# A change to a kernel

A Trainium2 kernel in raw Bass. Each change is traced through the code before it is run; then its result is given, and at the end why.

## The inputs

From the reference program:

~~~python
kernel_name = 'mk_cond_seq_d4_seqx_r4_7ec04a'
~~~

The reference program's inputs, by name, type and shape:

~~~text
x: float32 [4, 512, 256]
condB_gatescore: float32 [4]
itok_B_0_15: int32 [4]
itok_B_0_7: int32 [4]
itok_B_34_63: int32 [4]
fside_Bx16xSxS_0: float32 [4, 16, 512, 512]
mask_Bx1xSxS_bk0: bool [4, 1, 512, 512]
L0_cond_Wq: float32 [256, 256]
L0_cond_bq: float32 [256]
L0_cond_Wk: float32 [256, 256]
L0_cond_bk: float32 [256]
L0_cond_Wv: float32 [256, 256]
L0_cond_bv: float32 [256]
L0_cond_Wo: float32 [256, 256]
L0_cond_bo: float32 [256]
L0_cond_W1: float32 [256, 1024]
L0_cond_b1: float32 [1024]
L0_cond_W2: float32 [1024, 256]
L0_cond_b2: float32 [256]
L0_cond_gamma1: float32 [256]
L0_cond_beta1: float32 [256]
L0_cond_gamma2: float32 [256]
L0_cond_beta2: float32 [256]
L1_cond_down_W: float32 [64, 256]
L1_cond_down_b: float32 [64]
L1_cond_up_W: float32 [256, 64]
L1_cond_up_b: float32 [256]
L1_cond_expert_W: float32 [16, 64, 64]
L1_cond_expert_b: float32 [16, 64]
L1_cond_domain_emb: float32 [16, 64]
L1_cond_ln_gamma: float32 [256]
L1_cond_ln_beta: float32 [256]
L2_cond_Wi: float32 [8, 256, 1024]
L2_cond_bi: float32 [8, 1024]
L2_cond_Wo: float32 [8, 1024, 256]
L2_cond_bo: float32 [8, 256]
L2_cond_gamma: float32 [8, 256]
L2_cond_beta: float32 [8, 256]
L3_cond_W_ada: float32 [256, 512]
L3_cond_b_ada: float32 [512]
L3_cond_Wq: float32 [256, 256]
L3_cond_bq: float32 [256]
L3_cond_Wk: float32 [256, 256]
L3_cond_bk: float32 [256]
L3_cond_Wv: float32 [256, 256]
L3_cond_bv: float32 [256]
L3_cond_Wo: float32 [256, 256]
L3_cond_bo: float32 [256]
L3_cond_W1: float32 [256, 1024]
L3_cond_b1: float32 [1024]
L3_cond_W2: float32 [1024, 256]
L3_cond_b2: float32 [256]
L3_cond_g2: float32 [256]
L3_cond_beta2: float32 [256]
~~~

## The kernel

This version passes the check below. Parts that the changes do not touch are left out, as marked.

~~~python
from contextlib import ExitStack
import concourse.bass as bass
from concourse import mybir
P = 128
B, S, D, F = 4, 512, 256, 1024
H, DH = 16, 16
NT = S // P
ND = D // P
NF = F // P
A = 64
E16, E8 = 16, 8
GH = 4
HH = H // 2
UNITS = H * NT
QUADS = UNITS // GH
BATCH = 4 * GH
BATCHES = UNITS // BATCH
PT_RING = 8
ROW_RING = 32
BIAS_RING = 6
NEG = -1e30
# ... lines 22 to 27 stand in the diff
F32 = mybir.dt.float32
BF16 = mybir.dt.bfloat16
I32 = mybir.dt.int32
U8 = mybir.dt.uint8
TWO_PI = 6.283185307179586
PI_HI = 6.28125
PI_MID = round((TWO_PI - PI_HI) * 2 ** 23) / 2 ** 23
PI_LO = TWO_PI - PI_HI - PI_MID
PI_LIMIT = 3.1415925
ROUND = 12582912.0
RSQRT_MAGIC = 1597463007.0
ATTENTIONS = [(0, 0), (1, 0), (2, 0), (0, 1), (3, 0), (1, 1), (2, 1), (3, 1)]
ATT = {sl: a for a, sl in enumerate(ATTENTIONS)}
# ... lines 41 to 54 left out
def at(tick, engine, step, *args):
    EVENTS.append((tick, engine, step, args))
# ... lines 57 to 69 left out
    if k == 6:
        at(t + 6, "p", "res_l3", s)
def plan_turn(t, s, k):
# ... lines 73 to 82 stand in the diff
            at(u + 3, "a", "mid", s, l, i)
            at(u + 4, "v", "lo", s, l, i)
            at(u + 4, "sp", "parts", s, l, i)
    at(t + 2, "pe", "v", s, l, 0)
    at(t + 3, "v", "v", s, l, 0)
    at(t + 4, "pe", "v", s, l, 1)
    at(t + 5, "v", "v", s, l, 1)
def plan_ffn(t, s, f):
# ... lines 91 to 93 left out
    for i in range(NT):
        at(t + 9 + i, "pe", "ff_out", s, f, i)
    at(t + 11, "v", "ff_add", s, f, 0)
    at(t + 13, "v", "ff_add", s, f, 1)
def plan_out(t, s, l):
# ... lines 99 to 107 stand in the diff
    t += 17
    at(t, "pe", "turn_expert", s)
    plan_turn(t, s, 2)
    at(t + 1, "v", "expert", s)
    at(t + 3, "pe", "down", s)
    at(t + 3, "a", "down", s)
    at(t + 5, "pe", "expert", s)
# ... lines 115 to 122 left out
def qkv3(t, s):
    plan_turn(t, s, 4)
    plan_qkv(t + 3, s, 1)
def block3(t, s):
    plan_turn(t, s, 5)
    plan_ffn(t + 3, s, 2)
# ... lines 129 to 137 stand in the diff
    [(11, qkv3, 1), (12, norm(6), 0), (23, block2, 2), (40, block3, 0), (41, norm(4), 2), (48, norm(5), 2)],
    [(11, qkv3, 2), (12, norm(1), 3), (23, block0, 3), (48, norm(3), 3), (55, block2, 3)],
    [(9, norm(4), 3), (16, norm(5), 3), (23, norm(6), 1), (24, qkv3, 3), (36, block3, 1)],
    [(9, norm(6), 2), (15, block3, 2)],
    [(9, norm(6), 3), (15, block3, 3)],
]
# ... lines 144 to 155 stand in the diff
for _a, _stages in enumerate(BESIDE):
    if _a:
        plan_out(UNITS * _a + OUTPUT_AT[_a], *ATTENTIONS[_a - 1])
    for _t, _plan, _s in _stages:
        _plan(UNITS * _a + _t, _s)
# ... lines 161 to 164 left out
def plan_loads():
    ffns = sorted((first_tick("pe", "hidden", s, f), s, f) for s in range(B) for f in range(3))
    for n, (_, s, f) in enumerate(ffns):
        if n:
            _, s0, f0 = ffns[n - 1]
# ... lines 170 to 185 left out
    for t, e, step, args in EVENTS:
# ... lines 187 to 193 left out
    for _, _, k in found:
# ... lines 195 to 208 left out
def copy_sides():
    load = {}
    for t, e, step, _ in EVENTS:
# ... lines 212 to 215 left out
    for U in range(ALL_UNITS):
# ... lines 217 to 221 left out
        side = a < v
        if side:
            a += 0.5 + 1.4 * n
        else:
            v += 0.8 + 1.5 * n
        sides.append(side)
# ... lines 228 to 234 stand in the diff
BIAS_PAIRS = UNITS // 2 * len(BIASED)
def build(nc, T, out):
    with ExitStack() as ctx:
        def sb(name, shape, dt=F32):
            return ctx.enter_context(nc.sbuf_tensor(name, shape, dt))
        def sem(name):
            return ctx.enter_context(nc.semaphore(name))
        ident = sb("ident", [P, P])
        causal = sb("causal", [P, P], BF16)
        identb = sb("identb", [P, P], BF16)
        wq = [sb(f"wq{l}", [P, ND, D]) for l in range(2)]
# ... lines 246 to 248 left out
        bqk = [sb(f"bqk{l}", [P, 4]) for l in range(2)]
# ... lines 250 to 266 left out
        idx = sb("idx", [1, 2 * B], I32)
# ... lines 268 to 271 left out
        qs = sb("qs", [P, H, S], BF16)
        ks = sb("ks", [P, H, S], BF16)
        va = [sb(f"va{i}", [P, NT, HH, 3, DH]) for i in range(2)]
        pT = sb("pT", [P, PT_RING, NT, P])
        gT = sb("gT", [P, NF, S])
        bias = sb("bias", [P, BIAS_RING, 2, S])
# ... lines 278 to 284 left out
        spread = sb("spread", [P, 2 * P])
        ctxn = sb("ctxn", [P, ND, S])
        parts = [gT[:, 0:6, :].rearrange("p n t -> p (n t)").bitcast(BF16)[:, 3 * S * i:3 * S * (i + 1)]
# ... lines 288 to 295 left out
        scratch = bias[:].rearrange("p r h k -> p (r h) k")
        w_ada = scratch[:, 0:2, :]
        b_ada = scratch[0:B, 2, :]
# ... lines 299 to 314 stand in the diff
        setup_a = sem("setup_a")
        setup_t = sem("setup_t")
        ada_out = sem("ada_out")
        x_in = [sem(f"x_in{s}") for s in range(B)]
# ... lines 319 to 335 left out
        lo_done = sem("lo_done")
        parts_out = [sem(f"parts_out{i}") for i in range(4)]
        stack_in = [sem(f"stack_in{i}") for i in range(2)]
# ... lines 339 to 365 left out
        def unit(U):
            a, u = divmod(U, UNITS)
            l = ATTENTIONS[a][1]
            c, t, e, j = u // (2 * NT * GH), u // (2 * GH) % NT, u // GH % 2, u % GH
            return a, l, c, t, e, j, HH * c + 2 * j + e, (t + 1) * P if l == 0 else S
        def bias_pair(U):
            return (BIASED[U // UNITS] * UNITS + U % UNITS) // 2
# ... lines 373 to 378 stand in the diff
            for _, _, step, args in sorted((t, i, st, a) for i, (t, e, st, a) in enumerate(EVENTS)
                                           if e == "p" and st.startswith("res")):
                total += NT * (2 if step == "res_l0" else 1)
                if step == name and args[0] == s:
                    return total
        def load_bias(eng, n):
            a = [x for x in BIASED if BIASED[x] == n // (UNITS // 2)][0]
            _, _, _, t, _, _, hd, _ = unit(UNITS * a + n % (UNITS // 2) * 2)
            src = T["fside_Bx16xSxS_0"][ATTENTIONS[a][0], hd:hd + 3:2, t * P:(t + 1) * P, :]
            eng.dma_start(bias[:, n % BIAS_RING, :, :], src.rearrange("h p k -> p h k")).then_inc(bias_in[n % BIAS_RING], 16)
        def stack(eng, s, l, c):
            a, hs = ATT[s, l], slice(c * HH, (c + 1) * HH)
            eng.wait_ge(parts_out[2 * c], 16 * PARTS_Q * (a + 1))
# ... lines 392 to 403 stand in the diff
            sp.dma_start(norm_w[0][:, 0:2], T["L0_cond_gamma1"].rearrange("(c p) -> p c", p=P)).then_inc(load_a, 16)
            sp.dma_start(norm_w[0][:, 2:4], T["L0_cond_beta1"].rearrange("(c p) -> p c", p=P)).then_inc(load_a, 16)
            sp.dma_start(wq[0][:], T["L0_cond_Wq"].rearrange("(c p) n -> p c n", p=P)).then_inc(load_a, 16)
            sp.dma_start(wk[0][:], T["L0_cond_Wk"].rearrange("(c p) n -> p c n", p=P)).then_inc(load_a, 16)
            for c in range(2):
                sp.dma_start(bqk[0][:, 2 * c:2 * c + 1], T["L0_cond_bq"][c * P:(c + 1) * P].unsqueeze(1)).then_inc(load_a, 16)
# ... lines 410 to 417 stand in the diff
                if f == 1:
                    e8 = sp.value_load(idx[0:1, B + s:B + s + 1], min_val=0, max_val=E8 - 1)
                    return T["L2_cond_Wi" if part == 1 else "L2_cond_Wo"][bass.ds(e8, 1)].rearrange("a d f -> (a d) f")
# ... lines 421 to 431 left out
            def parts_to_dram(s, l, i):
                a, c, is_k = ATT[s, l], i // 2, i % 2
                hs = slice(c * HH, (c + 1) * HH)
                if a:
                    sp.wait_ge(stack_in[c], 96 * a)
                sp.wait_ge(lo_done, 4 * a + i + 1)
                dram, n = (k_dram, PARTS_K) if is_k else (q_dram, PARTS_Q)
                for j in range(n):
                    sp.dma_start(dram[hs, j].rearrange("h d t -> h (d t)"),
# ... lines 441 to 446 stand in the diff
                if s:
                    sp.wait_ge(ad_act, 2 * s)
                e16 = sp.value_load(idx[0:1, s:s + 1], min_val=0, max_val=E16 - 1)
# ... lines 450 to 452 left out
            def rows(s):
# ... lines 454 to 458 left out
                e8 = sp.value_load(idx[0:1, B + s:B + s + 1], min_val=0, max_val=E8 - 1)
                sp.dma_start(b1[1][:], T["L2_cond_bi"][bass.ds(e8, 1)].rearrange("a (j p) -> p (a j)", p=P)).then_inc(rows_in, 16)
                for j, name in enumerate(["L2_cond_bo", "L2_cond_gamma", "L2_cond_beta"]):
                    sp.dma_start(l2row[:, j, :], T[name][bass.ds(e8, 1)].rearrange("a d -> (a d)").partition_broadcast(P)).then_inc(rows_in, 16)
                sp.dma_start(ada[:], ada_dram[s].partition_broadcast(P)).then_inc(rows_in, 16)
# ... lines 464 to 470 stand in the diff
                    sp.wait_ge(pt_psum, V + 1)
                    load_bias(sp, bias_pair(V) + BIAS_RING)
# ... lines 473 to 475 left out
        def _(pool):
            n_const = [0]
            def const(ins):
                n_const[0] += 1
                ins.then_inc(consts, 1)
                pool.wait_ge(consts, n_const[0])
            const(pool.memset(ident[:], 0.0))
            const(pool.affine_select(out=ident[:], in_=ident[:], compare_op=ALU.not_equal, fill=1.0, base=0,
                                     pattern=[[-1, P]], channel_multiplier=1))
# ... lines 485 to 500 stand in the diff
            late(b_ada, T["L3_cond_b_ada"].partition_broadcast(B))
            late(down_raw, T["L1_cond_down_W"])
            late(up_raw, T["L1_cond_up_W"].rearrange("(c p) a -> p c a", p=P))
            late(up_t[A:A + 1, :], T["L1_cond_up_b"].unsqueeze(0))
            late(down_b[:], T["L1_cond_down_b"].unsqueeze(1))
            late(gate[:], T["condB_gatescore"].partition_broadcast(P))
# ... lines 507 to 516 left out
            late(ln1[:, 1, :], T["L1_cond_ln_beta"].partition_broadcast(P))
            late(wq[1][:], T["L3_cond_Wq"].rearrange("(c p) n -> p c n", p=P))
            late(wk[1][:], T["L3_cond_Wk"].rearrange("(c p) n -> p c n", p=P))
            late(wv[1][:], T["L3_cond_Wv"].rearrange("(c p) n -> p c n", p=P))
            for c in range(2):
                late(bqk[1][:, 2 * c:2 * c + 1], T["L3_cond_bq"][c * P:(c + 1) * P].unsqueeze(1))
# ... lines 523 to 534 stand in the diff
            def res(ins):
                pooled[0] += 1
                ins.then_inc(res_pool, 1)
# ... lines 538 to 561 left out
            def mask_term(m):
                pool.wait_ge(mask_in[m % 2], 16 * (m // 2 + 1))
                for keys in (slice(0, PIECE), slice(PIECE, S)):
                    pool.tensor_scalar(negmask[:, m % NT, keys], maskraw[:, m % 2, keys], NEG, None, ALU.mult).then_inc(mask_neg, 1)
# ... lines 566 to 568 left out
            def mask_pair(n, t):
                pool.wait_ge(bias_in[n % BIAS_RING], 16 * (n // BIAS_RING + 1))
                for i in range(PIECES):
                    keys = slice(i % 2 * PIECE, (i % 2 + 1) * PIECE)
                    b_n = bias[:, n % BIAS_RING, i // 2, keys]
                    pool.tensor_tensor(b_n, b_n, negmask[:, t, keys], ALU.add).then_inc(masked, 1)
# ... lines 575 to 578 left out
            for U in range(FIRST, LAST + 1):
                V = U + MASK_AHEAD
# ... lines 581 to 588 left out
        def _(act):
# ... lines 590 to 600 left out
            def copy(U):
# ... lines 602 to 605 left out
                act.activation(pT[:, U % PT_RING, 0:n // P, :],
                               turn_bank[U % 2][:, 0:n].rearrange("p (k q) -> p k q", q=P),
                               ACT.Identity).then_inc(pt_a, 1)
            def spread_copy(p):
# ... lines 610 to 612 left out
                act.activation(spread[:], ctx_bank[:, 2 * P:4 * P], ACT.Identity).then_inc(spread_done, 1)
            def feature_half(s, k):
                act.wait_ge(t_psum, TURN[s, k] + 1)
                w = {0: 0, 1: 1, 5: 2}.get(k)
                if w is None:
                    act.activation(hT[:, 0, :], dense_bank[0][:], ACT.Identity).then_inc(hT_a, 1)
                else:
                    act.activation(hT[:, 0, :], dense_bank[0][:], ACT.Identity, scale=norm_w[w][:, 0:1],
                                   bias=norm_w[w][:, 2:3]).then_inc(hT_a, 1)
            def hi(s, l, i):
# ... lines 623 to 626 left out
                act.activation(parts[i][:, 0, :], dense_bank[QK_BANK[i]][:], ACT.Identity,
                               bias=bqk[l][:, i:i + 1]).then_inc(hi_done, 1)
            def mid(s, l, i):
                act.wait_ge(rest_done, 4 * ATT[s, l] + i + 1)
                act.activation(parts[i][:, 1, :], rest[i % 2], ACT.Identity).then_inc(mid_done, 1)
            def gelu(s, f, j):
# ... lines 633 to 639 left out
                act.activation(gT[:, j, :], dense_bank[FF_BANK[j]][:], ACT.Gelu_apprx_sigmoid if f == 2 else ACT.Gelu,
                               bias=b1[f][:, j:j + 1]).then_inc(g_done, 1)
            def down(s):
                act.wait_ge(ad_psum, 5 * ADAPT[s] + 2)
                act.activation(aT, dense_bank[0][0:A, :], ACT.Gelu, bias=down_b[:]).then_inc(ad_act, 1)
            def expert(s):
                act.wait_ge(ad_psum, 5 * ADAPT[s] + 3)
                act.wait_ge(ad_wt, 2 * ADAPT[s] + 2)
                act.activation(eT[0:A, :], dense_bank[1][0:A, :], ACT.Identity, bias=exp_b[:, 2:3]).then_inc(ad_act, 1)
# ... lines 649 to 662 stand in the diff
                V = U - ACT_LAG
                if 0 <= V < ALL_UNITS and ON_ACT[V]:
                    copy(V)
                if 0 <= U < ALL_UNITS:
                    exponentials(U)
                V = U - SPREAD_COPY_AT
                if 0 <= V < ALL_UNITS and V % BATCH == 0:
# ... lines 670 to 676 stand in the diff
        @block.vector
        def _(v):
            n_setup = [0]
            def step(ins):
                n_setup[0] += 1
                ins.then_inc(setup_v, 1)
                v.wait_ge(setup_v, n_setup[0])
            count = [0]
            def link(ins):
# ... lines 686 to 716 stand in the diff
                step(v.reciprocal(sin_t[:, 20:22, :], sin_t[:, 18:20, :]))
                step(v.tensor_tensor(sin_t[:, 22:24, :], sin_t[:, 20:22, :], sin_t[:, 14:16, :], ALU.mult))
                assert n_setup[0] == SETUP_SILU
            def setup_weights():
                v.wait_ge(setup_t, 3)
                step(v.tensor_tensor(ada4, dense_bank[0][0:B, :], b_ada, ALU.add))
# ... lines 723 to 736 left out
            def rsqrt(s, k, i):
                var, bits, guess, sq = nwt[:, 0, :], nwt[:, 1, :], rstd[:], nwt[:, 2, :]
                v.wait_ge(vec, chain[0] if i else count[0])
                if i == 0:
                    for t in range(NT):
                        count[0] += 1
                        ins = v.bn_aggr(mv[:, t, :], stats[:, t, :])
                        if t < NT - 1:
                            ins.then_inc(vec, 1)
                elif i == 1:
                    ins = v.tensor_scalar(var, mv[:, :, 1], 1e-12 if k == 4 else 1e-5, None, ALU.add)
                elif i == 2:
                    ins = v.tensor_scalar(bits.bitcast(I32), var.bitcast(I32), 1, None, ALU.logical_shift_right)
                elif i == 3:
                    ins = v.tensor_scalar(guess.bitcast(I32), bits.bitcast(I32), -1.0, RSQRT_MAGIC, ALU.mult, ALU.add)
                elif i % 3 == 1:
                    ins = v.tensor_tensor(sq, guess, guess, ALU.mult)
# ... lines 754 to 759 left out
                ins.then_inc(vec, 1)
# ... lines 761 to 840 left out
            def expert(s):
                v.wait_ge(ad_psum, 5 * ADAPT[s] + 1)
                v.tensor_copy(exp_wt[:], dense_bank[2][0:A, 0:A]).then_inc(ad_wt, 1)
                v.wait_ge(expert_in, 16 * EXPERT_LOADS * (s + 1))
                v.tensor_tensor(exp_b[:, 2:3], exp_b[:, 0:1], exp_b[:, 1:2], ALU.add).then_inc(ad_wt, 1)
            def up_add(s, i):
                v.wait_ge(ad_psum, 5 * ADAPT[s] + 4 + i)
                tt = slice(2 * i, 2 * i + 2)
                v.tensor_tensor(xy[s][:, tt, :], pairs(dense_bank[UP_BANK[i]]), xy[s][:, tt, :], ALU.add).then_inc(up_done, 1)
                v.wait_ge(up_done, 2 * ADAPT[s] + i + 1)
            def maxima(U):
                a, l, c, t, e, j, hd, n = unit(U)
                m = mrow[:, U % ROW_RING:U % ROW_RING + 1]
                if l == 0:
                    v.wait_ge(s_psum, U + 1)
                    v.tensor_reduce(m, score_bank[U % 2][:, 0:n], AX_X, ALU.max, negate=True).then_inc(max_done, 1)
                else:
# ... lines 858 to 860 left out
                    v.tensor_tensor_reduce(out=prob_of(U), in0=score_bank[U % 2][:], in1=prob_of(U), scale=-1.0,
                                           scalar=3e38, op0=ALU.add, op1=ALU.min, accum_out=m).then_inc(max_done, 1)
            def copy(U):
                a, l, c, t, e, j, hd, n = unit(U)
# ... lines 865 to 867 left out
                v.tensor_copy(pT[:, U % PT_RING, 0:n // P, :],
                              turn_bank[U % 2][:, 0:n].rearrange("p (k q) -> p k q", q=P)).then_inc(pt_v, 1)
            def invert(p):
# ... lines 871 to 876 left out
                v.tensor_copy(rwide[:].rearrange("p t (h r) -> p (t h) r", r=DH),
                              rinv[:].unsqueeze(2).broadcast_to([P, BATCH, DH])).then_inc(inv_done, 1)
            def normalize(p):
# ... lines 880 to 882 left out
                    v.wait_ge(wo_psum, 2 * a)
                v.wait_ge(spread_done, p + 1)
                v.tensor_tensor(ctxn[:, c, t * P:(t + 2) * P], ctx_bank[:, 0:2 * P], spread[:], ALU.mult).then_inc(ctx_norm, 1)
# ... lines 886 to 892 stand in the diff
                for name, args in small[i].get(U, []):
                    do[name](*args)
            for U in range(FIRST, max(LAST + 1, ALL_UNITS + NORM_AT + 1)):
                slot(0, U)
                V = U - VEC_LAG
# ... lines 898 to 903 left out
                V = U - SUM_AT
                if 0 <= V < ALL_UNITS and V % BATCH == 0:
                    invert(V // BATCH)
                V = U - NORM_AT
                if 0 <= V < ALL_UNITS and V % BATCH == 0:
                    normalize(V // BATCH)
                if U == 16:
                    v.wait_ge(load_b, 16 * LOADS_B)
# ... lines 912 to 915 left out
        def _(pe):
            def dense_banks_free(upto):
# ... lines 918 to 924 left out
                if upto["up"]:
                    pe.wait_ge(up_done, 2 * upto["up"])
# ... lines 927 to 930 left out
            def turn_tokens(s, k):
                dense_banks_free(issued)
                src = h if k in (0, 1, 5) else xy[s]
                for t in range(NT):
                    pe.wait_ge(tok[k], NT * NTH[s, k] + t + 1)
                    for c in range(ND):
                        mm = pe.transpose(dense_bank[c][:, t * P:(t + 1) * P], src[:, t, c * P:(c + 1) * P], ident[:])
                mm.then_inc(t_psum, 1)
# ... lines 939 to 942 left out
            def qk(s, l, i):
                if i == 0:
                    hT_ready(s, 0 if l == 0 else 4)
                if l == 0 and i == 0:
# ... lines 947 to 953 stand in the diff
                    pe.wait_ge(rest_done, 4 * ATT[s, l] + 1)
                w, c0 = (wk[l] if i % 2 else wq[l]), (i // 2) * P
                for c in range(ND):
                    mm = pe.matmul(dense_bank[QK_BANK[i]][:], w[:, c, c0:c0 + P], hT[:, c, :], start=c == 0, stop=c == ND - 1)
                mm.then_inc(qk_psum, 1)
                if i == 3:
                    issued["qkv"] += 1
            def v_rows(s, l, i):
                if i:
                    pe.wait_ge(rest_done, 4 * ATT[s, l] + 2)
                for t in (2 * i, 2 * i + 1):
                    for c in range(ND):
                        mm = pe.matmul(dense_bank[V_BANK[i]][:, (t % 2) * D:(t % 2 + 1) * D], hT[:, c, t * P:(t + 1) * P],
                                       wv[l][:, c, :], start=c == 0, stop=c == ND - 1)
                mm.then_inc(v_psum, 1)
            def project(s, l, i):
# ... lines 970 to 972 left out
                for t in (2 * i, 2 * i + 1):
                    for c in range(ND):
                        mm = pe.matmul(dense_bank[i][:, (t % 2) * D:(t % 2 + 1) * D], ctxn[:, c, t * P:(t + 1) * P],
                                       wo[l][:, c, :], start=c == 0, stop=c == ND - 1)
                mm.then_inc(wo_psum, 1)
                if i == 1:
                    issued["out"] += 1
            def hidden(s, f, j):
# ... lines 981 to 986 left out
                for c in range(ND):
                    mm = pe.matmul(dense_bank[FF_BANK[j]][:], w1[:, c, j * P:(j + 1) * P], hT[:, c, :],
                                   start=c == 0, stop=c == ND - 1)
                mm.then_inc(f1_psum, 1)
            def ff_out(s, f, t):
# ... lines 992 to 999 left out
                if t % 2:
                    mm.then_inc(f2_psum, 1)
                if t == NT - 1:
                    issued["ffn"] += 1
            def turn_expert(s):
                pe.wait_ge(expert_in, 16 * EXPERT_LOADS * (s + 1))
                pe.wait_ge(ff_done, 2 * FFN[s, 0] + 2)
                pe.transpose(dense_bank[2][0:A, 0:A], exp_w[:], ident[0:A, 0:A]).then_inc(ad_psum, 1)
            def down(s):
                hT_ready(s, 2)
                if not ADAPT[s]:
                    pe.wait_ge(setup_v, SETUP_V)
                for c in range(ND):
                    mm = pe.matmul(dense_bank[0][0:A, :], down_t[:, c, :], hT[:, c, :], start=c == 0, stop=c == ND - 1)
                mm.then_inc(ad_psum, 1)
            def expert(s):
                pe.wait_ge(ad_act, 2 * ADAPT[s] + 1)
                pe.wait_ge(ad_wt, 2 * ADAPT[s] + 1)
                pe.matmul(dense_bank[1][0:A, :], exp_wt[:], aT, start=True, stop=True).then_inc(ad_psum, 1)
            def up(s):
                pe.wait_ge(ad_act, 2 * ADAPT[s] + 2)
                for t in range(NT):
                    mm = pe.matmul(dense_bank[UP_BANK[t // 2]][:, (t % 2) * D:(t % 2 + 1) * D], eT[:, t * P:(t + 1) * P],
                                   up_t[:], start=True, stop=True)
                    if t % 2:
                        mm.then_inc(ad_psum, 1)
                issued["up"] += 1
            def setup():
                dense_banks_free(issued)
                pe.wait_ge(load_b, 16 * LOADS_B)
                pe.wait_ge(setup_v, SETUP_SILU)
                for c in range(ND):
                    mm = pe.matmul(dense_bank[0][0:B, :], sin_t[:, 22 + c, :], w_ada[:, c, :], start=c == 0, stop=c == ND - 1)
                mm.then_inc(setup_t, 1)
                for c in range(ND):
                    mm = pe.transpose(dense_bank[1][:, c * A:(c + 1) * A], down_raw[:, c * P:(c + 1) * P], ident[0:A, 0:A])
                mm.then_inc(setup_t, 1)
# ... lines 1037 to 1045 stand in the diff
                mm = pe.matmul(score_bank[U % 2][:, 0:n], qs[:, hd, t * P:(t + 1) * P], ks[:, hd, 0:n],
                               start=True, stop=l == 1)
                if l == 0:
                    mm = pe.matmul(score_bank[U % 2][:, n - P:n], identb[:], causal[:], start=False, stop=True)
                mm.then_inc(s_psum, 1)
# ... lines 1051 to 1054 left out
            def turn(U):
                a, l, c, t, e, j, hd, n = unit(U)
# ... lines 1057 to 1059 left out
                for k in range(n // P):
                    mm = pe.transpose(turn_bank[U % 2][:, k * P:(k + 1) * P], prob_of(U)[:, k * P:(k + 1) * P], ident[:])
                mm.then_inc(pt_psum, 1)
            def values(w):
                a, l, c, t, e, _, _, n = unit(GH * w)
# ... lines 1065 to 1069 left out
                for k in range(n // P):
                    for j in range(GH):
                        v_h = va[a % 2][:, k, GH * c + j, :, :].rearrange("p x d -> p (x d)")[:, e * DH:e * DH + 32]
                        mm = pe.matmul(ctx_bank[32 * j:32 * (j + 1), t % 2 * P:(t % 2 + 1) * P], v_h,
                                       pT[:, (GH * w + j) % PT_RING, k, :],
                                       start=e == 0 and k == 0, stop=e == 1 and k == n // P - 1)
                mm.then_inc(ctx_psum, 1)
            def spread_sums(p):
                pe.wait_ge(inv_done, p + 1)
                if p:
                    pe.wait_ge(spread_done, p)
                for w in range(2):
                    mm = pe.transpose(ctx_bank[:, (2 + w) * P:(3 + w) * P], rwide[:, w, :], ident[:])
# ... lines 1083 to 1089 stand in the diff
                    pe.wait_ge(consts, CONSTS)
                if 0 <= U < ALL_UNITS:
                    scores(U)
                V = U - TURN_LAG
                if 0 <= V < ALL_UNITS:
                    turn(V)
                V = U - VALUES_AT
                if 0 <= V < ALL_UNITS and V % GH == 0:
                    values(V // GH)
                V = U - SPREAD_AT
# ... lines 1100 to 1103 left out
QK_BANK = (2, 0, 1, 2)
V_BANK = (1, 0)
FF_BANK = (2, 0, 1, 2, 0, 1, 2, 0)
FF_OUT_BANK = (1, 2)
UP_BANK = (2, 0)
MASK_AHEAD = 4
PIECES = 4
PIECE = S // 2
# ... lines 1112 to 1119 stand in the diff
_NAMES += ["L0_cond_" + n for n in "Wq bq Wk bk Wv bv Wo bo W1 b1 W2 b2 gamma1 beta1 gamma2 beta2".split()]
_NAMES += ["L1_cond_" + n for n in "down_W down_b up_W up_b expert_W expert_b domain_emb ln_gamma ln_beta".split()]
_NAMES += ["L2_cond_" + n for n in "Wi bi Wo bo gamma beta".split()]
_NAMES += ["L3_cond_" + n for n in "W_ada b_ada Wq bq Wk bk Wv bv Wo bo W1 b1 W2 b2 g2 beta2".split()]
def kernel(**inputs):
# ... lines 1125 to 1131 left out
    step = np.float32(-math.log(10000.0) / (half - 1))
    arrays["freqs"] = np.exp(np.arange(half, dtype=np.float32) * step).astype(np.float32)
    T = {n: nc.dram_tensor("in_" + n, a.shape, mybir.dt.from_np(a.dtype), kind="ExternalInput").ap()
# ... lines 1135 to 1139 left out
~~~

## The check

Each version is built for the chip and then run in the instruction-level simulator with its race detector on. The run must end, and the outputs must be finite and agree with the reference within bounds. A version can fail by a data race, a semaphore race, a deadlock, NaN or inf, wrong values, a read of memory that it has not written, or a refusal by the build. The simulator fills memory that was never written with NaN and refuses most reads of bytes that still belong to an earlier tile. The race detector takes semaphore waits and drains, with what follows from them, as order. Queue order serves between TensorE's matmuls and transposes, except in the row-tile case below; on another engine it does not order a compute instruction's write after an earlier compute instruction's read, whatever the distance. It also counts as data races, when nothing orders them, two engines on one PSUM bank and 32-partition quadrant, reads included; two matmuls from different row tiles of one tiling mode into one bank and quadrant; and two Pool instructions in which different Q7 cores both read or both write the same 16 partitions, the cores being counted from each operand's start partition. A wait on an engine's compute instruction covers its earlier compute instructions. Most reads of SBUF or PSUM bytes last written under another tensor's name are refused, padding included.

## Change 1, to the kernel above

~~~diff
--- before.py
+++ after.py
@@ -22,6 +22,8 @@
 PARTS_Q = 5
 PARTS_K = 3
 STACK = [(0, 2, 0, 0), (2, 3, 1, 0), (5, 3, 2, 0)]
+PAIRS = [((q0 + j) % 3, (k0 + j) % 3) for _, n, q0, k0 in STACK for j in range(n)]
+EARLY = 2 * P
 ALU = mybir.AluOpType
 ACT = mybir.ActivationFunctionType
 AX_X = mybir.AxisListType.X
@@ -73,10 +75,10 @@
     at(t, "pe", "turn_tokens", s, k)
     at(t + 1, "v", "feature_half", s, k)
     at(t + 1, "a", "feature_half", s, k)
-def plan_qkv(t, s, l):
+def plan_qkv(t, s, l, second=6):
     for c in range(2):
         for i in (2 * c, 2 * c + 1):
-            u = t + 6 * c
+            u = t + second * c
             at(u + i % 2, "pe", "qk", s, l, i)
             at(u + 1, "a", "hi", s, l, i)
             at(u + 2, "v", "rest", s, l, i)
@@ -99,9 +101,9 @@
     for i in range(2):
         at(t + i, "pe", "project", s, l, i)
         at(t + i + 1, "v", "residual", s, l, i)
-def qkv0(t, s):
+def qkv0(t, s, second=6):
     plan_turn(t, s, 0)
-    plan_qkv(t + 3, s, 0)
+    plan_qkv(t + 3, s, 0, second)
 def block0(t, s):
     plan_turn(t, s, 1)
     plan_ffn(t + 3, s, 0)
@@ -129,9 +131,9 @@
     at(t + 17, "a", "store", s)
 def norm(k):
     return lambda t, s: plan_norm(t, s, k)
-STACKS_AT = [(-6, 5)] + [(-28, 4)] * 2 + [(-20, 4)] + [(-28, 4)] * 3 + [(-20, 4)]
+STACKS_AT = [(-2, 11)] + [(-28, 4)] * 2 + [(-20, 4)] + [(-28, 4)] * 3 + [(-20, 4)]
 BESIDE = [
-    [(0, norm(0), 1), (6, qkv0, 1), (24, norm(0), 2)],
+    [(-5, norm(0), 1), (6, qkv0, 1), (24, norm(0), 2)],
     [(11, qkv0, 2), (12, norm(1), 0), (23, block0, 0), (48, norm(3), 0), (55, block2, 0)],
     [(8, norm(4), 0), (15, norm(5), 0), (22, norm(1), 1), (23, qkv3, 0), (35, block0, 1), (42, norm(0), 3), (60, norm(3), 1)],
     [(3, block2, 1), (20, norm(4), 1), (23, qkv0, 3), (27, norm(1), 2), (34, norm(5), 1), (36, block0, 2), (61, norm(3), 2)],
@@ -144,12 +146,16 @@
 OUTPUT_AT = [None, 8, 8, 20, 8, 8, 8, 8, 8]
 for _a, (_s, _l) in enumerate(ATTENTIONS):
     for _c, _t in enumerate(STACKS_AT[_a]):
-        at(UNITS * _a + _t, "a" if _a + _c == 0 else "sp", "stack", _s, _l, _c)
+        at(UNITS * _a + _t, "sp", "stack", _s, _l, _c)
 plan_norm(-20, 0, 0)
 at(-14, "v", "setup_scale")
-qkv0(-14, 0)
-at(10, "v", "setup_angles")
-at(10, "a", "setup_sin")
+qkv0(-14, 0, 13)
+at(-12, "v", "selectors")
+at(-12, "a", "setup_sin")
+for _g in range(4):
+    at(-6 + _g, "pe", "restack", _g)
+    at(-6 + _g, "v", "restack", _g)
+    at(-6 + _g, "a", "restack", _g)
 at(20, "v", "setup_silu")
 at(21, "pe", "setup")
 at(22, "v", "setup_weights")
@@ -228,7 +234,7 @@
     return sides
 ON_ACT = copy_sides()
 COPIES_A = [sum(ON_ACT[:U]) for U in range(ALL_UNITS + 1)]
-LOADS_A = 12
+LOADS_A = 10
 LOADS_B = 9 + 2 * 4 + 6 + 3 + 4 + 1
 EXPERT_LOADS = 3
 ROW_LOADS = 5
@@ -299,16 +305,26 @@
         ada4 = scratch[0:B, 3, :]
         down_raw = scratch[0:A, 4, 0:D]
         up_raw = scratch[:, 4, D:D + ND * A].rearrange("p (c a) -> p c a", a=A)
-        sin_t = scratch[:, 5, 0:96].rearrange("p (n b) -> p n b", b=B)
-        tok_i = scratch[:, 5, 96:96 + B].bitcast(I32)
+        sin_t = scratch[:, 5, 0:100].rearrange("p (n b) -> p n b", b=B)
+        tok_i = scratch[:, 5, 100:100 + B].bitcast(I32)
         freq = scratch[:, 5, 104:105]
         q_dram = nc.dram_tensor("q_parts", (H, PARTS_Q, DH, S), BF16).ap()
         k_dram = nc.dram_tensor("k_parts", (H, PARTS_K, DH, S), BF16).ap()
+        spare = bias[:, 3, :, :].rearrange("p h k -> p (h k)")
+        select = spare[:, 0:6 * P].bitcast(BF16).rearrange("p (e x m) -> p e x m", e=2, x=6)
+        ident32 = spare[:, 6 * P:6 * P + 32]
         ada_dram = nc.dram_tensor("ada_rows", (B, 2 * D), F32).ap()
         bank = [ctx.enter_context(nc.psum_tensor(f"bank{i}", [P, S], F32)) for i in range(8)]
         score_bank, turn_bank, ctx_bank, dense_bank = bank[0:2], bank[2:4], bank[4], bank[5:8]
         load_a = sem("load_a")
         load_b = sem("load_b")
+        idx_in = sem("idx_in")
+        angle_in = sem("angle_in")
+        select_done = sem("select_done")
+        early_q = sem("early_q")
+        early_k = sem("early_k")
+        early_q_done = sem("early_q_done")
+        early_k_done = sem("early_k_done")
         consts = sem("consts")
         setup_v = sem("setup_v")
         setup_p = sem("setup_p")
@@ -373,6 +389,11 @@
         def prob_of(U):
             _, l, _, _, _, _, _, n = unit(U)
             return prob[:, U % 3, 0:n] if l == 0 else bias[:, bias_pair(U) % BIAS_RING, U % 2, :]
+        def early_heads(g):
+            h0 = 4 * (g % 2) + g // 2
+            return h0, h0 + 2
+        def early_bank(g):
+            return turn_bank[g % 2], (ctx_bank, dense_bank[2])[g % 2]
         def res_count(s, layer):
             name, n = {0: ("res_l0", 2), 2: ("res_l2", 1), 3: ("res_l3", 1)}[layer]
             total = 0
@@ -392,12 +413,13 @@
             eng.wait_ge(parts_out[2 * c + 1], 16 * PARTS_K * (a + 1))
             if a:
                 eng.wait_ge(s_psum, UNITS * (a - 1) + UNITS // 2 * (c + 1))
+            cols = slice(EARLY if a + c == 0 else 0, S)
             for r, k, q0, k0 in STACK:
                 rows = slice(r * DH, (r + k) * DH)
-                eng.dma_start(qs[rows, hs, :],
-                              q_dram[hs, q0:q0 + k].rearrange("h p d t -> (p d) h t")).then_inc(stack_in[c], 16)
-                eng.dma_start(ks[rows, hs, :],
-                              k_dram[hs, k0:k0 + k].rearrange("h p d t -> (p d) h t")).then_inc(stack_in[c], 16)
+                eng.dma_start(qs[rows, hs, cols],
+                              q_dram[hs, q0:q0 + k, :, cols].rearrange("h p d t -> (p d) h t")).then_inc(stack_in[c], 16)
+                eng.dma_start(ks[rows, hs, cols],
+                              k_dram[hs, k0:k0 + k, :, cols].rearrange("h p d t -> (p d) h t")).then_inc(stack_in[c], 16)
         @block.sync
         def _(sp):
             sp.dma_start(xy[0][:], T["x"][0].rearrange("(t p) d -> p t d", p=P)).then_inc(x_in[0], 16)
@@ -410,8 +432,8 @@
                 sp.dma_start(bqk[0][:, 2 * c + 1:2 * c + 2], T["L0_cond_bk"][c * P:(c + 1) * P].unsqueeze(1)).then_inc(load_a, 16)
             sp.dma_start(wv[0][:], T["L0_cond_Wv"].rearrange("(c p) n -> p c n", p=P)).then_inc(load_a, 16)
             sp.dma_start(bv[0][:], T["L0_cond_bv"].partition_broadcast(P)).then_inc(load_a, 16)
-            sp.dma_start(idx[:, 0:B], T["itok_B_0_15"].unsqueeze(0)).then_inc(load_a, 16)
-            sp.dma_start(idx[:, B:2 * B], T["itok_B_0_7"].unsqueeze(0)).then_inc(load_a, 16)
+            sp.dma_start(idx[:, 0:B], T["itok_B_0_15"].unsqueeze(0)).then_inc(idx_in, 16)
+            sp.dma_start(idx[:, B:2 * B], T["itok_B_0_7"].unsqueeze(0)).then_inc(idx_in, 16)
             for s in range(1, B):
                 sp.dma_start(xy[s][:], T["x"][s].rearrange("(t p) d -> p t d", p=P)).then_inc(x_in[s], 16)
             def ffn_source(s, f, part):
@@ -441,6 +463,7 @@
                                  parts[i][:, j % 3, :]).then_inc(parts_out[i], 16)
             def bias_first():
                 sp.wait_ge(setup_v, SETUP_V)
+                sp.wait_ge(early_k, 4)
                 for n in range(BIAS_RING):
                     load_bias(sp, n)
             def expert(s):
@@ -464,7 +487,7 @@
             steps = dense_steps("sp")
             do = {"parts": parts_to_dram, "stack": lambda s, l, c: stack(sp, s, l, c), "w1": load_w1, "w2": load_w2,
                   "expert": expert, "rows": rows, "bias_first": bias_first}
-            sp.wait_ge(load_a, 16 * LOADS_A)
+            sp.wait_ge(idx_in, 32)
             for U in range(FIRST, LAST + 1):
                 V = U - BIAS_AT
                 if 0 <= V < ALL_UNITS and V % 2 == 1 and V // UNITS in BIASED and bias_pair(V) + BIAS_RING < BIAS_PAIRS:
@@ -485,16 +508,44 @@
             assert n_const[0] == CONST_IDENT
             def late(dst, src):
                 pool.dma_start(dst, src).then_inc(load_b, 16)
-            late(tok_i, T["itok_B_34_63"].partition_broadcast(P))
-            late(freq, T["freqs"].unsqueeze(1))
+            pool.dma_start(tok_i, T["itok_B_34_63"].partition_broadcast(P)).then_inc(angle_in, 16)
+            pool.dma_start(freq, T["freqs"].unsqueeze(1)).then_inc(angle_in, 16)
+            const(pool.memset(va[0][:], 0.0))
+            const(pool.memset(va[1][:], 0.0))
+            n_setup = [0]
+            def step(ins):
+                n_setup[0] += 1
+                ins.then_inc(setup_p, 1)
+                pool.wait_ge(setup_p, n_setup[0])
+            r = lambda i: sin_t[:, i, :]
+            def scaled(dst, src, factor, addend):
+                step(pool.tensor_scalar(r(24), src, factor, None, ALU.mult))
+                step(pool.tensor_tensor(dst, r(24), addend, ALU.add))
+            pool.wait_ge(angle_in, 32)
+            step(pool.tensor_copy(r(0), tok_i))
+            step(pool.tensor_scalar(r(2), r(0), 0.01, None, ALU.mult))
+            scaled(r(3), r(2), -64.0, r(0))
+            scaled(r(4), r(2), -32.0, r(3))
+            scaled(r(5), r(2), -4.0, r(4))
+            scaled(r(1), r(5), 0.01, r(2))
+            step(pool.tensor_scalar(r(2), r(1), 4000.0, None, ALU.mult))
+            step(pool.tensor_scalar(r(3), r(2), freq, None, ALU.mult))
+            for i, quarter in ((0, 0.0), (1, 0.25)):
+                step(pool.tensor_scalar(r(4), r(3), 1.0 / TWO_PI, quarter, ALU.mult, ALU.add))
+                step(pool.tensor_scalar(r(5), r(4), ROUND, None, ALU.add))
+                step(pool.tensor_scalar(r(6), r(5), ROUND, None, ALU.subtract))
+                scaled(r(7), r(6), -PI_HI, r(3))
+                scaled(r(8), r(6), -PI_MID, r(7))
+                scaled(r(9), r(6), -PI_LO, r(8))
+                step(pool.tensor_scalar(r(10), r(9), quarter * TWO_PI, PI_LIMIT, ALU.add, ALU.min))
+                step(pool.tensor_scalar(r(12 + i), r(10), -PI_LIMIT, None, ALU.max))
+            assert n_setup[0] == SETUP_ANGLES
             const(pool.memset(identb[:], 0.0))
             const(pool.affine_select(out=identb[:], in_=identb[:], compare_op=ALU.not_equal, fill=1.0, base=0,
                                      pattern=[[-1, P]], channel_multiplier=1))
             const(pool.memset(causal[:], 0.0))
             const(pool.affine_select(out=causal[:], in_=causal[:], compare_op=ALU.is_ge, fill=NEG, base=0,
                                      pattern=[[-1, P]], channel_multiplier=1))
-            const(pool.memset(va[0][:], 0.0))
-            const(pool.memset(va[1][:], 0.0))
             const(pool.memset(eT[A:A + 1, :], 1.0))
             assert n_const[0] == CONSTS
             late(w_ada, T["L3_cond_W_ada"].rearrange("(c p) n -> p c n", p=P))
@@ -523,12 +574,9 @@
                 late(bqk[1][:, 2 * c + 1:2 * c + 2], T["L3_cond_bk"][c * P:(c + 1) * P].unsqueeze(1))
             late(bv[1][:], T["L3_cond_bv"].partition_broadcast(P))
             pool.wait_ge(load_b, 16 * LOADS_B)
-            pool.tensor_copy(sin_t[:, 0, :], tok_i).then_inc(setup_p, 1)
-            pool.wait_ge(setup_p, 1)
-            pool.tensor_scalar(wq[1][:], wq[1][:], 0.25, None, ALU.mult).then_inc(setup_p, 1)
-            pool.wait_ge(setup_p, 2)
-            pool.tensor_scalar(bqk[1][:, 0:4:2], bqk[1][:, 0:4:2], 0.25, None, ALU.mult).then_inc(setup_p, 1)
-            pool.wait_ge(setup_p, 3)
+            step(pool.tensor_scalar(wq[1][:], wq[1][:], 0.25, None, ALU.mult))
+            step(pool.tensor_scalar(bqk[1][:, 0:4:2], bqk[1][:, 0:4:2], 0.25, None, ALU.mult))
+            assert n_setup[0] == SETUP_P
             pool.wait_ge(setup_v, SETUP_ADA)
             pool.dma_start(ada_dram, ada4).then_inc(ada_out, 16)
             pooled = [0]
@@ -649,14 +697,21 @@
             def store(s):
                 act.wait_ge(ff_done, 2 * FFN[s, 2] + 2)
                 act.dma_start(out[s].rearrange("(t p) d -> p t d", p=P), xy[s][:]).then_inc(stored, 16)
+            def restack(g):
+                act.wait_ge(early_q, g + 1)
+                h0 = early_heads(g)[0]
+                act.activation(qs[:, h0:h0 + 3:2, 0:EARLY],
+                               early_bank(g)[0][:].rearrange("p (h t) -> p h t", h=2), ACT.Identity).then_inc(early_q_done, 1)
             def setup_sin():
-                act.wait_ge(setup_v, SETUP_ANGLES)
+                act.wait_ge(setup_p, SETUP_ANGLES)
                 act.activation(sin_t[:, 14:16, :], sin_t[:, 12:14, :], ACT.Sin).then_inc(setup_a, 1)
                 act.wait_ge(setup_a, 1)
                 act.activation(sin_t[:, 16:18, :], sin_t[:, 14:16, :], ACT.Exp, scale=-1.0).then_inc(setup_a, 1)
             steps = dense_steps("a")
             do = {"feature_half": feature_half, "stack": lambda s, l, c: stack(act, s, l, c), "hi": hi, "mid": mid, "gelu": gelu, "down": down, "expert": expert,
-                  "store": store, "setup_sin": setup_sin}
+                  "store": store, "restack": restack, "setup_sin": setup_sin}
+            act.wait_ge(consts, CONST_IDENT)
+            act.activation(spread[:, 0:P], ident[:], ACT.Identity)
             act.wait_ge(load_a, 16 * LOADS_A)
             act.wait_ge(setup_v, SETUP_SCALE)
             for U in range(FIRST, max(LAST + 1, ALL_UNITS + NORM_AT)):
@@ -670,7 +725,7 @@
                     spread_copy(V // BATCH)
                 if U == 16:
                     act.wait_ge(load_b, 16 * LOADS_B)
-                    act.wait_ge(setup_p, 3)
+                    act.wait_ge(setup_p, SETUP_P)
                 for step, args in steps.get(U, []):
                     do[step](*args)
             act.wait_ge(stored, 16 * B)
@@ -686,31 +741,24 @@
                 count[0] += 1
                 ins.then_inc(vec, 1)
                 v.wait_ge(vec, count[0])
-            r = lambda i: sin_t[:, i, :]
             def setup_scale():
                 v.wait_ge(load_a, 16 * LOADS_A)
                 step(v.tensor_scalar(wq[0][:], wq[0][:], 0.25, None, ALU.mult))
                 step(v.tensor_scalar(bqk[0][:, 0:4:2], bqk[0][:, 0:4:2], 0.25, None, ALU.mult))
                 assert n_setup[0] == SETUP_SCALE
-            def setup_angles():
-                v.wait_ge(setup_p, 1)
-                step(v.tensor_scalar(r(2), r(0), 0.01, None, ALU.mult))
-                step(v.scalar_tensor_tensor(out=r(3), in0=r(2), scalar=-64.0, in1=r(0), op0=ALU.mult, op1=ALU.add))
-                step(v.scalar_tensor_tensor(out=r(4), in0=r(2), scalar=-32.0, in1=r(3), op0=ALU.mult, op1=ALU.add))
-                step(v.scalar_tensor_tensor(out=r(5), in0=r(2), scalar=-4.0, in1=r(4), op0=ALU.mult, op1=ALU.add))
-                step(v.scalar_tensor_tensor(out=r(1), in0=r(5), scalar=0.01, in1=r(2), op0=ALU.mult, op1=ALU.add))
-                step(v.tensor_scalar(r(2), r(1), 4000.0, None, ALU.mult))
-                step(v.tensor_scalar(r(3), r(2), freq, None, ALU.mult))
-                for i, quarter in ((0, 0.0), (1, 0.25)):
-                    step(v.tensor_scalar(r(4), r(3), 1.0 / TWO_PI, quarter, ALU.mult, ALU.add))
-                    step(v.tensor_scalar(r(5), r(4), ROUND, None, ALU.add))
-                    step(v.tensor_scalar(r(6), r(5), ROUND, None, ALU.subtract))
-                    step(v.scalar_tensor_tensor(out=r(7), in0=r(6), scalar=-PI_HI, in1=r(3), op0=ALU.mult, op1=ALU.add))
-                    step(v.scalar_tensor_tensor(out=r(8), in0=r(6), scalar=-PI_MID, in1=r(7), op0=ALU.mult, op1=ALU.add))
-                    step(v.scalar_tensor_tensor(out=r(9), in0=r(6), scalar=-PI_LO, in1=r(8), op0=ALU.mult, op1=ALU.add))
-                    step(v.tensor_scalar(r(10), r(9), quarter * TWO_PI, PI_LIMIT, ALU.add, ALU.min))
-                    step(v.tensor_scalar(r(12 + i), r(10), -PI_LIMIT, None, ALU.max))
-                assert n_setup[0] == SETUP_ANGLES
+            def selectors():
+                v.wait_ge(consts, CONST_IDENT)
+                link(v.memset(select, 0.0))
+                link(v.tensor_reduce(ident32, ident[:].rearrange("p (g c) -> p c g", c=32), AX_X, ALU.add))
+                for r, parts_of in enumerate(PAIRS):
+                    for side, x in enumerate(parts_of):
+                        v.tensor_copy(select[:, :, 3 * side + x, r * DH:(r + 1) * DH],
+                                      ident32.rearrange("p (e d) -> p e d", e=2)).then_inc(select_done, 1)
+            def restack(g):
+                v.wait_ge(early_k, g + 1)
+                h0 = early_heads(g)[0]
+                v.tensor_copy(ks[:, h0:h0 + 3:2, 0:EARLY],
+                              early_bank(g)[1][:].rearrange("p (h t) -> p h t", h=2)).then_inc(early_k_done, 1)
             def setup_silu():
                 v.wait_ge(setup_a, 2)
                 step(v.tensor_scalar(sin_t[:, 18:20, :], sin_t[:, 16:18, :], 1.0, None, ALU.add))
@@ -886,7 +934,7 @@
             steps = dense_steps("v")
             do = {"stats": stats_of, "rsqrt": rsqrt, "apply": apply, "apply_late": apply_late,
                   "feature_half": feature_half, "rest": rest_of, "lo": lo, "v": values_out, "residual": residual,
-                  "ff_add": ff_add, "expert": expert, "up_add": up_add, "setup_angles": setup_angles, "setup_scale": setup_scale,
+                  "ff_add": ff_add, "expert": expert, "up_add": up_add, "selectors": selectors, "restack": restack, "setup_scale": setup_scale,
                   "setup_silu": setup_silu, "setup_weights": setup_weights}
             small = [dense_steps(f"v{i}") for i in range(SLOTS)]
             def slot(i, U):
@@ -947,7 +995,7 @@
                     pe.wait_ge(load_a, 16 * LOADS_A)
                     pe.wait_ge(setup_v, SETUP_SCALE)
                 if l == 1 and i == 0:
-                    pe.wait_ge(setup_p, 3)
+                    pe.wait_ge(setup_p, SETUP_P)
                 if i == 2:
                     pe.wait_ge(v_done, 4 * ATT[s, l] + 2)
                 if i == 3:
@@ -1037,9 +1085,26 @@
                 for c in range(ND):
                     mm = pe.transpose(dense_bank[2][0:A, c * P:(c + 1) * P], up_raw[:, c, :], ident[:])
                 mm.then_inc(setup_t, 1)
+            def restack(g):
+                if g == 0:
+                    pe.wait_ge(lo_done, 2)
+                    pe.wait_ge(select_done, 2 * len(PAIRS))
+                if g >= 2:
+                    pe.wait_ge(early_q_done, g - 1)
+                    pe.wait_ge(early_k_done, g - 1)
+                for side, signal in ((0, early_q), (1, early_k)):
+                    for n, hd in enumerate(early_heads(g)):
+                        rows = slice(32 * (hd // 2), 32 * (hd // 2 + 1))
+                        for x in range(3):
+                            mm = pe.matmul(early_bank(g)[side][:, n * EARLY:(n + 1) * EARLY], select[rows, hd % 2, 3 * side + x, :],
+                                           parts[side][rows, x, 0:EARLY], start=x == 0, stop=x == 2)
+                    mm.then_inc(signal, 1)
             def scores(U):
                 a, l, c, t, e, j, hd, n = unit(U)
-                if U % (UNITS // 2) == 0:
+                if U == 0:
+                    pe.wait_ge(early_q_done, 4)
+                    pe.wait_ge(early_k_done, 4)
+                if U == 4 * HH // 2 or U % (UNITS // 2) == 0 and U:
                     pe.wait_ge(stack_in[hd // HH], 96 * (a + 1))
                 if U >= 2:
                     pe.wait_ge(p_done if unit(U - 2)[1] == 0 else max_done, U - 1)
@@ -1083,7 +1148,7 @@
                 mm.then_inc(spread_psum, 1)
             steps = dense_steps("pe")
             do = {"turn_tokens": turn_tokens, "qk": qk, "v": v_rows, "project": project, "hidden": hidden,
-                  "ff_out": ff_out, "turn_expert": turn_expert, "down": down, "expert": expert, "up": up, "setup": setup}
+                  "ff_out": ff_out, "turn_expert": turn_expert, "down": down, "expert": expert, "up": up, "setup": setup, "restack": restack}
             pe.wait_ge(consts, 2)
             for U in range(FIRST, max(LAST + 1, ALL_UNITS + NORM_AT + 1)):
                 if U == 0:
@@ -1112,8 +1177,9 @@
 CONST_IDENT = 2
 CONSTS = CONST_IDENT + 7
 SETUP_SCALE = 2
-SETUP_ANGLES = SETUP_SCALE + 5 + 2 + 2 * 8
-SETUP_SILU = SETUP_ANGLES + 3
+SETUP_ANGLES = 2 + 4 * 2 + 2 + 2 * (3 + 3 * 2 + 2)
+SETUP_P = SETUP_ANGLES + 2
+SETUP_SILU = SETUP_SCALE + 3
 SETUP_ADA = SETUP_SILU + 2
 SETUP_V = SETUP_ADA + 2
 _NAMES = ["x", "condB_gatescore", "itok_B_0_15", "itok_B_0_7", "itok_B_34_63", "fside_Bx16xSxS_0", "mask_Bx1xSxS_bk0"]
~~~

### Trace

1. The diff in order, without judgement.
   - Constants `PAIRS` (8 pairs) and `EARLY = 256` are added.
   - `plan_qkv` and `qkv0` take `second`. The first stack ticks become (-2, 11), sample 1's norm moves to -5, and every stack goes to "sp".
   - `selectors` and `setup_sin` sit at -12, and `restack` 0..3 at -6..-3 on PE, Vector and Scalar.
   - `LOADS_A` goes 12 to 10, with `LOADS_B` unchanged.
   - `sin_t` grows to 25 rows, `tok_i` moves, and `spare`, `select` and `ident32` lie in bias slot 3. Seven semaphores are new.
   - `early_heads` and `early_bank` use banks 2, 3, 4 and 7. The first stack copies only columns 256:512.
   - idx loads signal `idx_in`. `bias_first` waits for `early_k`.
   - Pool takes the angle arithmetic, and `tok_i` and `freq` signal `angle_in`.
   - Scalar and Vector gain `restack`, and Scalar gains a first activation into `spread`.
   - PE gains `restack`, the waits in `scores` change, and the SETUP constants change.

2. Loads of group A. Gamma, beta, wq, wk, four bqk columns, wv and bv make 10. The idx pair now gives `idx_in` 32, and `sp.wait_ge(idx_in, 32)` precedes the `value_load` calls in the step loop. The count agrees.

3. Pool angle count. One copy and one multiply make 2, four `scaled` calls make 8, two multiplies make 2, and each loop trip is 3 + 6 + 2 = 11. The total is 34, equal to `2 + 4 * 2 + 2 + 2 * 11`, and two more steps reach `SETUP_P` = 36. Each step waits for its own increment, so `r(24)` can be reused. Row 24 ends at column 100, `tok_i` occupies 100:104, and `freq` is 104. These do not overlap.

4. Constants on Pool. Ident 2, va 2, identb 2, causal 2 and eT 1 give 9 = `CONSTS`. The moved memsets leave the total unchanged.

5. Selector bytes. `bias[:, 3]` is scratch rows 6 and 7, while the setup data uses rows 0 to 5. `select` takes 768 words and `ident32` words 768:800 of 1024. The `memset` and reduction go through `link`, which waits, and eight pairs times two sides give 16 = `2 * len(PAIRS)`. `ident32[p, c]` is 1 where p % 32 = c, so `select[rows, hd % 2, ...]` picks one head from a 32-partition group. The values and initialisation hold.

6. Is the first half of the stacked data complete? `scores(0)` waits for four copies on each side. Groups 0..3 hold heads (0,2), (4,6), (1,3), (5,7), covering all eight heads for columns 0:256. Units 0..15 have t = 0 or 1 and read at most 256 keys. U = 16 is `4 * HH // 2` and waits for stack c = 0, whose six DMAs add 96. The column split is consistent.

7. Reuse of the banks across groups. Group 2 waits for `early_q_done` 1 and `early_k_done` 1 before rewriting banks 2 and 4, and group 3 waits for 2 before banks 3 and 7. Bank 7 is also the bank of `qk` i = 3 at tick 3, but PE passes `scores(0)` and its waits for 4 at tick 0. This suspicion closes with `pe.wait_ge(early_k_done, 4)`.

8. What do the matmuls inside one group do? For g = 0, `early_heads(0)` is (0, 2). The first head has `rows = slice(32 * (hd // 2), ...)` = 0:32 and writes `early_bank(0)[0][:, 0:256]`, which is bank 2 on 128 partitions. The second has rows 32:64 and writes `[:, 256:512]` of the same bank. Both operands start at the row group, so K = 32 places them in row tiles 0 and 32 of one tiling mode, with the same four output quadrants.

9. Does anything order these two? Between n = 0 and n = 1 there is only the `for x in range(3)` loop. `mm.then_inc(signal, 1)` comes after both heads, and no `wait_ge` stands between them. Disjoint columns do not help: the Trainium skill's PSUM page says different row tiles may not access one bank at the same time, and that software must synchronise them. It measured a collision error or wrong sums from such pairs. The check excepts row tiles from TensorE queue order. The pair therefore collides in g = 0 on bank 2, and again on the k side in bank 4. Group 1 (heads 4, 6) has row tiles 64 and 96, group 2 has 0 and 32, and group 3 has 64 and 96. Every group has the fault.

10. Is that place reached? It needs `lo_done` 2, `select_done` 16 and group A's loads, none of which depends on `load_b`. Its tick is -6, before `scores`.

11. Group B's loads. `late(tok_i, ...)` and `late(freq, ...)` are removed from `load_b`, yet `LOADS_B` remains 9 + 8 + 6 + 3 + 4 + 1 = 31. Printed before the change are tok_i, freq, w_ada, b_ada, down_raw, up_raw, up_t, down_b and gate, which make the 9. wq, wk, wv give 3, bqk 4 and bv 1. Some of the lines behind 8 and 6 are left out, but the diff adds no `late`, so if the earlier total was exact it is now 29. `pool.wait_ge(load_b, 16 * LOADS_B)` would then ask for 496 where 464 arrives. Pool would stop there and `setup_p` would never reach 36. That is a second fault, on a path that does not hold back the early restack.

12. The Scalar activation into `spread` waits for `CONST_IDENT`, reads `ident`, and writes bytes that the same engine rewrites much later. It adds nothing to the ranking.

13. Weighing. The row-tile collision in `restack(0)` follows from printed lines on every schedule and is met at tick -6. The short count of `load_b` would halt the run, but the colliding matmuls would execute before the stall ends the simulation. The forecast is a data race on PSUM bank 2, with the deadlock as the nearest alternative.

Verdict before the run: it fails with a data race (chance of passing: 3 in 100).

### Result

The version failed with a data race.

~~~text
PsumBankConflict: PSUM bank conflict (core 0): PE WRITE(bank2) and the earlier PE WRITE(bank2) both use PSUM bank 2, partitions 0-31, and nothing orders them: the earlier instruction is PE instruction #23 and engine PE is only synchronized with PE instructions through #16. PSUM collision: two Tensor Engine matmuls from different row tiles (stationary operands at SBUF partitions 0 and 32, tiling mode 32x128) write the same PSUM bank quadrant (partitions 0-127 and 0-127) without ordering. The PE array runs different row tiles of one tiling mode concurrently; on trn2 this is NRT error 1004 (PSUM_COLLISION) at 4 or more fp32 columns per matmul and silently wrong sums at 1-2 columns.
Prior Instruction I-8420 :  PE Matmult out=[dt.float32@bank2_set:[[512, 128], [1, 256]]] in=[dt.bfloat16@gT_set+1024:[[8192, 32], [1, 256]], dt.bfloat16@bias_set+6400:[[12288, 32], [1, 128]]] start_tensor_calc=False stop_tensor_calc=True tile_size=(32, 128) tile_position=(0, 0) 
Current Instruction I-8421 :  PE Matmult out=[dt.float32@bank2_set+256:[[512, 128], [1, 256]]] in=[dt.bfloat16@gT_set+262144:[[8192, 32], [1, 256]], dt.bfloat16@bias_set+399360:[[12288, 32], [1, 128]]] start_tensor_calc=True stop_tensor_calc=False tile_size=(32, 128) tile_position=(32, 0) 
~~~

## Trying a fix

Steps 8 and 9 found this: I-8420 is head 0's last matmul at tile_position (0, 0), I-8421 head 2's first at (32, 0), both in bank2. Pairing heads 2g and 2g + 1 gives each group one row tile. Step 11's count is mended too, likely 29 loads.

~~~diff
--- before.py
+++ after.py
@@ -236,5 +236,5 @@
 COPIES_A = [sum(ON_ACT[:U]) for U in range(ALL_UNITS + 1)]
 LOADS_A = 10
-LOADS_B = 9 + 2 * 4 + 6 + 3 + 4 + 1
+LOADS_B = 7 + 2 * 4 + 6 + 3 + 4 + 1
 EXPERT_LOADS = 3
 ROW_LOADS = 5
@@ -391,6 +391,6 @@
             return prob[:, U % 3, 0:n] if l == 0 else bias[:, bias_pair(U) % BIAS_RING, U % 2, :]
         def early_heads(g):
-            h0 = 4 * (g % 2) + g // 2
-            return h0, h0 + 2
+            h0 = 2 * g
+            return h0, h0 + 1
         def early_bank(g):
             return turn_bank[g % 2], (ctx_bank, dense_bank[2])[g % 2]
@@ -701,5 +701,5 @@
                 act.wait_ge(early_q, g + 1)
                 h0 = early_heads(g)[0]
-                act.activation(qs[:, h0:h0 + 3:2, 0:EARLY],
+                act.activation(qs[:, h0:h0 + 2, 0:EARLY],
                                early_bank(g)[0][:].rearrange("p (h t) -> p h t", h=2), ACT.Identity).then_inc(early_q_done, 1)
             def setup_sin():
@@ -758,5 +758,5 @@
                 v.wait_ge(early_k, g + 1)
                 h0 = early_heads(g)[0]
-                v.tensor_copy(ks[:, h0:h0 + 3:2, 0:EARLY],
+                v.tensor_copy(ks[:, h0:h0 + 2, 0:EARLY],
                               early_bank(g)[1][:].rearrange("p (h t) -> p h t", h=2)).then_inc(early_k_done, 1)
             def setup_silu():
~~~

Group g now uses only row tile 32g, and groups 2 and 3 reuse a pair of banks only after both copies from it. The copies cover heads 0 to 7 once. The main risk is LOADS_B: seven of its nine printed loads remain, but the lines behind 8 and 6 are left out, so 29 is an inference. A wrong total would give a deadlock or a race. The remaining waits of the restack look sound. Chance of passing: 83 in 100.

The patched version passed the check.

The run confirms the patched version under the check, not on a chip. The patch cures the row-tile fault: it changes which heads share a bank, adds no wait, and gives up only the former pairing; all early copies stay. The `LOADS_B` hunk partly guesses at left-out lines. The pass shows that at least 29 loads arrive, but no run tested that hunk alone or showed that 31 would halt.

## Why change 1 failed

The rule that decides the case is in the check and on the PSUM page of the Trainium skill: queue order does not serve between different row tiles of one tiling mode on one bank and quadrant, whatever the columns. That page measured error 1004 at 4 or more fp32 columns per matmul, and these matmuls write 256, so the same error is to be expected on a chip. Before the change no `restack` matmul existed: the first stack was built wholly by DMAs through `q_dram` and `k_dram`.

The trace in hindsight. The forecast was right, and steps 8 and 9 decided it. Step 11's second fault is supported by its count: with two loads moved away, 464 arrives where 496 is asked for, if the earlier total was exact. That total rests partly on left-out lines. The patched version passed with a total of 29, which agrees with that count. The halt itself was never run, since the race stopped the simulation first. The other groups' collisions in step 9 were not run either.

To carry over. When a change packs several matmuls with operands of fewer than 128 partitions into one PSUM bank, work out each matmul's row tile from its operands' start partition: two different row tiles of one tiling mode on one bank and quadrant need a wait or an explicit drain that orders them, even for disjoint columns. Between matmuls of the same row tile, queue order serves.
